# A change to a kernel

A Trainium2 kernel in raw Bass. Each change is traced through the code before it is run; then its result is given, and at the end why.

## The inputs

From the reference program:

~~~python
kernel_name = 'mk_gnn_preln_d1_gnn_r8_98e71b'
_drawn_inputs = setup_inputs
def setup_inputs(seed: int=0):
    np.random.seed(seed)
    _w = jnp.asarray
    def _rec_inputs():
        import jax
        import jax.numpy as jnp
        _gk = jax.random.key(seed)
        x = -0.0005121 + 1.001 * jax.random.normal(jax.random.fold_in(_gk, 1), (12500, 64), jnp.float32)
        _s = jax.random.randint(jax.random.fold_in(_gk, 2), (100000,), 0, 12500, jnp.int32)
        _d = jax.random.randint(jax.random.fold_in(_gk, 3), (100000,), 0, 12500, jnp.int32)
        _loop = jnp.arange(12500, dtype=jnp.int32)
        src = jnp.concatenate([_s, _d, _loop])
        dst = jnp.concatenate([_d, _s, _loop])
        _o = jnp.argsort(dst, stable=True)
        src = src[_o]
        dst = dst[_o]
        edge_weight1 = jax.random.uniform(jax.random.fold_in(_gk, 12), (212500, 1), jnp.float32, 0.0, 0.999999)
        return (x, src, dst, edge_weight1)
    x, src, dst, edge_weight1 = _rec_inputs()
    def _L0_gnn_setup():
        import jax, jax.numpy as jnp
        import numpy as np
        N_NODES = 6250
        N_EDGES = 100000
        NODE_NF = 64
        HIDDEN_NF = 128
        def _linear_params(key, fan_in, fan_out):
            kw, kb = jax.random.split(key)
            bound = 1.0 / np.sqrt(fan_in)
            W = jax.random.uniform(kw, (fan_in, fan_out), minval=-bound, maxval=bound, dtype=jnp.float32)
            b = jax.random.uniform(kb, (fan_out,), minval=-bound, maxval=bound, dtype=jnp.float32)
            return (W, b)
        key = jax.random.key(seed)
        ks = jax.random.split(key, 8)
        h = jax.random.normal(ks[0], (N_NODES, NODE_NF), dtype=jnp.float32)
        row = jax.random.randint(ks[1], (N_EDGES,), 0, N_NODES)
        col = jax.random.randint(ks[2], (N_EDGES,), 0, N_NODES)
        dist = jax.random.uniform(ks[3], (N_EDGES, 1), dtype=jnp.float32)
        eW1, eb1 = _linear_params(ks[4], 2 * NODE_NF + 1, HIDDEN_NF)
        eW2, eb2 = _linear_params(ks[5], HIDDEN_NF, HIDDEN_NF)
        nW1, nb1 = _linear_params(ks[6], HIDDEN_NF + NODE_NF, HIDDEN_NF)
        nW2, nb2 = _linear_params(ks[7], HIDDEN_NF, NODE_NF)
        return {'h': h, 'row': row, 'col': col, 'dist': dist, 'eW1': eW1, 'eb1': eb1, 'eW2': eW2, 'eb2': eb2, 'nW1': nW1, 'nb1': nb1, 'nW2': nW2, 'nb2': nb2}
    _L0_gnn_all = _L0_gnn_setup()
    _L0_gnn_in = {k: v for k, v in _L0_gnn_all.items() if k in ('eW1', 'eb1', 'eW2', 'eb2', 'nW1', 'nb1', 'nW2', 'nb2')}
    del _L0_gnn_all
    return {'x': x, 'src': src, 'dst': dst, 'edge_weight1': edge_weight1, 'L0_gnn_eW1': _L0_gnn_in['eW1'], 'L0_gnn_eb1': _L0_gnn_in['eb1'], 'L0_gnn_eW2': _L0_gnn_in['eW2'], 'L0_gnn_eb2': _L0_gnn_in['eb2'], 'L0_gnn_nW1': _L0_gnn_in['nW1'], 'L0_gnn_nb1': _L0_gnn_in['nb1'], 'L0_gnn_nW2': _L0_gnn_in['nW2'], 'L0_gnn_nb2': _L0_gnn_in['nb2']}
def setup_inputs(seed=0):
    import zlib
    import numpy as np
    out = dict(_drawn_inputs(seed))
    spreads = {}
    factors = {'edge_weight1': 43.543, 'L0_gnn_eb1': 2.706, 'L0_gnn_nb1': 4.602}
    for name, (base, spread) in spreads.items():
        noise = np.random.default_rng([zlib.crc32(name.encode()), seed]).standard_normal(out[name].shape)
        drawn = base * np.exp(spread * noise) if base else spread * noise
        out[name] = jnp.asarray(drawn.astype(out[name].dtype))
    for name, factor in factors.items():
        out[name] = (out[name] * factor).astype(out[name].dtype)
    return out
~~~

## The kernel

This version passes the check below. Parts that the changes do not touch are left out, as marked.

~~~python
import concourse.bass as bass
from concourse import mybir
from contextlib import ExitStack
N, NF, HF = 12500, 64, 128
E = 212500
P = 128
NB = (N + P - 1) // P
NPAD = NB * P
LAST = N - (NB - 1) * P
NBIN = NB + 1
C = 1664
LASTC = E - (P - 1) * C
GC = 4
SC = 32
NS = C // SC
LR = 4
R = 1 << LR
CHB = ((SC * P + NBIN * (R - 1)) // R + NBIN + P - 1) // P
# ... lines 19 to 33 stand in the diff
HC = SC // 2
# ... lines 35 to 38 left out
MARK = 0x4000
# ... lines 40 to 54 stand in the diff
    rows_d = rec_d[0:TRASH, :].rearrange("c (r w) -> (c r) w", w=4)
    q_d = nc.dram_tensor("q_d", (NPAD, HF), fp32).ap()
    hT_d = nc.dram_tensor("hT_d", (NF, NPAD + P), fp32).ap()
    u_d = nc.dram_tensor("u_d", (HF, NPAD), fp32).ap()
    with ExitStack() as ctx:
        def sb(name, shape, dt):
            return ctx.enter_context(nc.sbuf_tensor(name, shape, dt))
        def sem(name):
            return ctx.enter_context(nc.semaphore(name))
        iof = sb("iof", [P, P], fp32)
        iob = sb("iob", [P, P], bf16)
        pidx = sb("pidx", [P, 1], fp32)
        identf = sb("identf", [P, P], fp32)
        identb = sb("identb", [P, P], bf16)
        ones = sb("ones", [P, P], bf16)
# ... lines 70 to 81 stand in the diff
        W1ab = sb("W1ab", [NF, 2, HF], fp32)
        c_bc = sb("c_bc", [P, HF], fp32)
# ... lines 84 to 89 left out
        nb1c = sb("nb1c", [HF, 1], fp32)
# ... lines 91 to 97 left out
        AGG = BIG
# ... lines 99 to 103 left out
        AO = [part(o1 + k * GC * P // 2, GC * P // 2).bitcast(fp16).rearrange("p (c a) -> p c a", a=P) for k in range(4)]
        o1 += 2 * GC * P
        BV = [part(o1 + k * 4 * PW, 4 * PW).bitcast(fp16).rearrange("p (c n) -> p c n", n=PW) for k in range(3)]
# ... lines 107 to 109 left out
        HOT = SC * NBIN
        OHA = part(o1, HOT).bitcast(bf16)
        VTAIL = part(o1 + HOT, NPL * 5 * SC).bitcast(bf16)
        REC = [part(k * CW * 4, CW * 4) for k in range(4)]
# ... lines 114 to 119 stand in the diff
        NH = C // HC
# ... lines 121 to 124 left out
        HD = (NBIN + 15) // 16
# ... lines 126 to 155 left out
        GA = sb("GA", [P, 4 * U * HF], fp32)
        used = [0]
        def ga(shape, dt):
            o, used[0] = used[0], used[0] + shape[1]
            assert used[0] <= 4 * U * HF
            t = GA[:, o:o + shape[1]]
            return t if dt == fp32 else t.bitcast(dt)
# ... lines 163 to 171 left out
        SI = ga([P, NS], fp32)
# ... lines 173 to 178 stand in the diff
        PX = ga([P, 2 * SC], i32)
        MSK = ga([P, NJ], i32)
        BITS = ga([P, CB2], i32)
# ... lines 182 to 220 stand in the diff
            o1 += cols
            assert o1 <= 3584
            return ED[:, o1 - cols:o1]
        SIDE = [ed(R * 4) for k in range(4)]
        XI, SJ, S1, AIX = ed(NS + 1), ed(NS), ed(NS), ed(NS).bitcast(i32)
# ... lines 226 to 232 stand in the diff
        BTt = [ed(2 * P).bitcast(bf16) for k in range(2)]
        assert o1 <= 3072
        SELC = ED[:, CH // 2:CH // 2 + 4 * CW].bitcast(bf16).rearrange("p (c b) -> p c b", b=CW)
        assert CH // 2 + 4 * CW <= CH
        banks = [ctx.enter_context(nc.psum_tensor(f"bk{i}", [P, 512], fp32)) for i in range(8)]
        TRb = banks[4][:, 256:512].bitcast(bf16)
        PZ = [banks[2 + k][:, 0:PW] for k in range(2)]
        DZ = [banks[2 + k][:, PW:PW + 3 * CHB] for k in range(2)]
        XTb = banks[6][:, 256:512].bitcast(bf16)
        TPb = banks[0][:, :].bitcast(bf16)[:, 0:512]
# ... lines 243 to 256 stand in the diff
        NW = 12
        def blocks(g, engine):
# ... lines 259 to 264 stand in the diff
        OFF = 2 * NU + 6
        NSLOT = NR + NU
# ... lines 267 to 270 left out
        when = {x: n for n, x in enumerate(x for x in map(step, range(NSLOT)) if x)}
# ... lines 272 to 283 left out
        def flip_at(t):
            for d in (2, 3):
                if t % 2 == OFF % 2 and bits_at(t - d) is not None:
# ... lines 287 to 293 stand in the diff
                t0 = 24 + 30 * q
# ... lines 295 to 302 left out
        def stage_out(e, q):
            e.wait_ge(s["ht"], 2 * (q + 1))
            e.dma_start(hT_d[:, q * CB * P:(q + 1) * CB * P], HT[q % 2][:, :]).then_inc(s_hq[q % 2], 16)
            if q == NCH - 1:
                e.dma_start(hT_d[:, NPAD:NPAD + P], HT[q % 2][:, 0:P]).then_inc(s_hq[q % 2], 16)
# ... lines 308 to 313 stand in the diff
            w, rows = size(c)
            return t[c * 512:c * 512 + w, :].rearrange("(p j) f -> p (j f)", j=4)
        @block.sync
        def _(e):
# ... lines 318 to 351 left out
            for t in range(32, OFF + 8 * (NS + 2)):
# ... lines 353 to 359 left out
                if (t - OFF - 23) % 8 == 0 and 0 <= q < NS:
                    side(q)
# ... lines 362 to 409 stand in the diff
        def _(e):
            e.memset(SRC[:, LASTC:C], NB * P).then_inc(s["ms"], 1)
            e.memset(DST[:, LASTC:C], 0).then_inc(s["ms"], 1)
            e.memset(TWv[:, LASTC:C], 0.0).then_inc(s["ms"], 1)
# ... lines 414 to 419 left out
            e.memset(onef[:, :], 1.0).then_inc(s["io"], 1)
            e.memset(epsc[:, :], EPS).then_inc(s["ep"], 1)
            iv = INI.rearrange("p (r w) -> p r w", w=4)
            e.memset(INI, 0).then_inc(s["cst"], 1)
            e.wait_ge(s["cst"], 1)
# ... lines 425 to 431 stand in the diff
            e.memset(BITS[:, :], 0).then_inc(s["cst"], 1)
# ... lines 433 to 459 left out
            for v in range(8 * (NS + 2) + 4):
# ... lines 461 to 464 left out
                for q, c in ((v // 8 - 1, v % 8 - 4), (v // 8 - 2, v % 8 + 4)):
                    if 0 <= q < NS and 0 <= c < CHB:
# ... lines 467 to 485 stand in the diff
            def link(ins):
                own[0] += 1
                ins.then_inc(s_v, 1)
                e.wait_ge(s_v, own[0])
# ... lines 490 to 495 left out
            e.tensor_scalar(iw, iw, 13, MARK << 16, ALU.logical_shift_left, ALU.bitwise_or).then_inc(s["ini"], 1)
# ... lines 497 to 594 left out
            def values(n):
# ... lines 596 to 604 left out
                elif n == 3:
                    e.wait_ge(s["ed"], 48)
                    e.tensor_single_scalar(DST, DST, MARK, op=ALU.bitwise_or).then_inc(s["vp"], 1)
                elif n == 4:
                    e.tensor_scalar(T32, TWI, LOW, MARK, ALU.bitwise_and, ALU.bitwise_or).then_inc(s["vp"], 1)
                elif n == 5:
# ... lines 611 to 626 stand in the diff
                link(e.tensor_scalar(dd[:, :], dd[:, :], cl[:, 1:2], None, ALU.mult))
                link(e.scalar_tensor_tensor(out=dl[:, :], in0=SI[:, :], scalar=cl[:, 2:3], in1=dd[:, :],
                                            op0=ALU.mult, op1=ALU.add))
                e.sem_inc(s["df"], 1)
# ... lines 631 to 686 left out
            def indexed(q):
# ... lines 688 to 704 stand in the diff
                X = XC[q % 2]
                nx = sum(16 * (1 + (r == NCH - 1)) for r in range(q % 2, q + 1, 2))
# ... lines 707 to 711 left out
                e.sem_inc(s["xm"], 1)
                if q == NCH - 3:
                    e.memset(X[:, CB - 1, :], 0.0).then_inc(s["ms"], 1)
            def norm2(q, _):
                e.wait_ge(s["rt"], q + 1)
                link(e.reciprocal(st[:, 3, :], st[:, 3, :]))
                e.sem_inc(s["rcp"], 1)
            node = node_steps(((0, 0, norm1), (0, 3, norm2)))
            e.wait_ge(s["zero"], 16 * 16)
            for t in range(NR + OFF + 4):
                v = t - OFF
# ... lines 723 to 729 stand in the diff
                    differences()
                elif 6 <= t <= 18 and t % 2 == 0:
# ... lines 732 to 740 left out
                if v >= 8 and v % 8 == 3:
# ... lines 742 to 749 stand in the diff
# ... lines 750 to 760 left out
            link(e.tensor_copy(B2[:, :, :], b2s[:, 0:1, :].broadcast_to([P, U, HF])))
            link(e.memset(AGG[:, 16 * CW:NPAD], 0.0))
# ... lines 763 to 831 stand in the diff
                t = XR[c % 6][0:rows, :]
# ... lines 833 to 852 stand in the diff
            def warm(bank=7):
                e.matmul(banks[bank][:, :], ones[:, :],
                         ones[:, :].rearrange("p (a b) -> p a b", a=1).broadcast_to([P, 4, P]), start=True, stop=True)
            for k in range(20):
                warm()
            ring = (0, 1, 3, 5, 6, 7)
# ... lines 859 to 992 left out
            for t in range(NR + OFF + 4):
# ... lines 994 to 1012 left out
                if 0 <= v < NR:
# ... lines 1014 to 1030 stand in the diff
                e.wait_ge(s["oh"], g + 1)
                ge(e, s["oT"], g)
                for u in range(tiles(g)):
                    last = e.transpose(TPb[:, u * P:(u + 1) * P], OHb[k][:, u, :], identb[:, :])
                last.then_inc(s["tp"], 1)
            def mB(g, k):
                vs = blocks(g, mybir.EngineType.PE)
                e.wait_ge(s["oT"], g + 1)
                e.wait_ge(s["st"], g + 1)
# ... lines 1040 to 1046 stand in the diff
                last.then_inc(s["z1"], 1)
            def mC(g, k):
# ... lines 1049 to 1053 left out
                for u in range(n):
                    last = e.matmul(z[:, u * HF:(u + 1) * HF], E1[k % 2][:, u * P:(u + 1) * P], W2[:, :],
                                    start=False, stop=(u == n - 1))
                last.then_inc(s["z2"], 1)
            def mD(g, k):
# ... lines 1059 to 1061 left out
                for u in range(tiles(g)):
                    last = e.matmul(banks[6 + k % 2][:, u * P:(u + 1) * P], E2[k % 2][:, u * HF:(u + 1) * HF],
                                    OHf[k][:, u, :], start=True, stop=True)
# ... lines 1065 to 1071 stand in the diff
                e.matmul(banks[1][:, 0:P], nW1a[:, :], HU, start=True, stop=True).then_inc(s["um"], 1)
# ... lines 1073 to 1093 left out
                e.wait_ge(s["ad"], (FINAL + c) * U + tiles(FINAL + c) + 1)
# ... lines 1095 to 1129 left out
        def _(e):
# ... lines 1131 to 1231 left out
            def tcopy(g, k):
                e.wait_ge(s["tp"], g + 1)
                ge(e, s["z1"], g - 1)
                n = tiles(g) * P
                e.activation(OHT[k % 2][:, 0:n], TPb[:, 0:n], ACT.Copy).then_inc(s["oT"], 1)
                ge(e, s["ap"], g - 3)
                e.activation(OHf[k][:, 0:tiles(g), :], OHb[k][:, 0:tiles(g), :], ACT.Copy).then_inc(s["of"], 1)
            def silu1(g, k):
                e.wait_ge(s["z1"], g + 1)
                ge(e, s["z2"], g - 1)
                n = tiles(g) * P
                e.activation(E1[k % 2][:, 0:n], banks[2][:, 0:n], ACT.Silu, bias=eb1c[:, :]).then_inc(s["e1"], 1)
            def silu2(g, k):
                e.wait_ge(s["z2"], g + 1)
                ge(e, s["ap"], g - 1)
                n = tiles(g) * HF
                e.activation(E2[k % 2][:, 0:n], banks[4][:, 0:n], ACT.Silu).then_inc(s["e2"], 1)
            def load_h(i):
                e.dma_start(HU, hT_d[:, ds(i * P, P)]).then_inc(s["hl"], 16)
            def node_part(i):
                e.wait_ge(s["um"], i + 1)
# ... lines 1253 to 1304 stand in the diff
    import numpy as _np
# ... lines 1306 to 1317 left out
~~~

## The check

Each version is built for the chip and then run in the instruction-level simulator with its race detector on. The run must end, and the outputs must be finite and agree with the reference within bounds. A version can fail by a data race, a semaphore race, a deadlock, NaN or inf, wrong values, a read of memory that it has not written, or a refusal by the build. The simulator fills memory that was never written with NaN and refuses most reads of bytes that still belong to an earlier tile.

## Change 1, to the kernel above

~~~diff
--- before.py
+++ after.py
@@ -19,15 +19,24 @@
 CH = CHB * P
 CW = CHB * R
 U = 4
-NG = 440
-NT = NG * U
-TRASH = NT * P // R
+CPT = P // R
+NCK = E // R + NB
+NTL = (NCK + CPT - 1) // CPT
+NV = NTL + NB - 1
+NG = (NV + U - 1) // U
+BT16 = 16
+ND16 = (NTL + BT16 - 1) // BT16
+VR = 224
+NVR = (NV + VR - 1) // VR
+NFR = ((NTL + U - 1) // U + VR - 1) // VR
+RING = 256
+GR = 16
+TRASH = ND16 * BT16 * CPT
 SIDE0 = TRASH + NS * CH
-CPT = P // R
-assert E // R + NB * CPT <= NT * CPT
+assert NV == 1770 and NG == 443 and NTL == 1673
 NFC = N // 512
 LASTF = (N - NFC * 512) // 4
-assert NFC * 512 + 4 * LASTF == N and NG % 8 == 0
+assert NFC * 512 + 4 * LASTF == N
 EPS = 1e-5
 POSB = 13
 ND = 24 - POSB
@@ -40,15 +49,18 @@
 LOW = 0x1FFF
 ROWS = [2 * (j % NJ) + j // NJ for j in range(NBT)]
 CB2 = 16
-FINAL = (E // P + 3) // U
-TAIL = (FINAL + 1) // 8 * 8
 NF2 = NFC + 1
-assert (NG - 1) * U < E // P + NB <= NT and FINAL + NFC == NG - 1
+FINAL = NG - 1 - NFC
+TAIL = FINAL // 8 * 8
+def last_visit(b):
+    return (E // R + b) // CPT + b
+assert all(last_visit(min(4 * c + 3, NB - 1)) // U <= FINAL + c for c in range(NF2))
 def ge(eng, sem, val):
     if not isinstance(val, int) or val > 0:
         eng.wait_ge(sem, val)
 def gnn(nc, x, src, dst, ew, eW1, eb1, eW2, eb2, nW1, nb1, nW2, nb2, out):
     fp32, bf16, i32, fp16 = mybir.dt.float32, mybir.dt.bfloat16, mybir.dt.int32, mybir.dt.float16
+    i16 = mybir.dt.int16
     ALU, ACT, AX = mybir.AluOpType, mybir.ActivationFunctionType, mybir.AxisListType
     ds = bass.ds
     rec_d = nc.dram_tensor("rec_d", (SIDE0 + 4 * P, R * 4), fp32).ap()
@@ -70,12 +82,14 @@
         negb = sb("negb", [P, P], bf16)
         onef = sb("onef", [1, 1], fp32)
         Ls = sb("Ls", [P, P], bf16)
-        LATE = sb("LATE", [P, NT], i32)
+        LATE = sb("LATE", [P, 5 * NVR * VR // U], i32)
         BT = LATE[0:1, :]
+        VT = LATE[64:65, :]
+        FREE = LATE[96:97, :]
         LD = LATE[:, 0:ND * P // 2].bitcast(bf16).rearrange("p (k a) -> p k a", a=P)
         BK = LATE[:, ND * P // 2:(ND * P + C) // 2].bitcast(bf16)
         IO4 = LATE[:, (ND * P + C) // 2:(ND * P + C) // 2 + 2 * NBIN].bitcast(bf16).rearrange("p (b r) -> p b r", r=4)
-        assert (ND * P + C) // 2 + 2 * NBIN <= NT
+        assert (ND * P + C) // 2 + 2 * NBIN <= 5 * NVR * VR // U
         Um = sb("Um", [P, P], bf16)
         NMI = sb("NMI", [P, P], bf16)
         onesf = sb("onesf", [P, P], fp32)
@@ -114,6 +128,18 @@
         assert o1 + HOT + NPL * 5 * SC <= NPAD and 16 * CW <= C
         OHS = sb("OHS", [P, 2 * HOT], bf16)
         OH = [t.rearrange("p (u b r) -> p u b r", r=4, b=NBIN) for t in (OHA, OHS[:, :])]
+        MK = OHS[:, 3072:3072 + NVR * VR]
+        assert 3072 + NVR * VR <= 4864 and 4864 + 1024 <= 2 * HOT
+        oo = 0
+        def late(cols):
+            nonlocal oo
+            oo += 2 * cols
+            assert oo <= 3072
+            return OHS[:, oo - 2 * cols:oo].bitcast(fp32)
+        VM = [late(VR) for k in range(2)]
+        V1, V2 = late(VR // 2).bitcast(bf16), late(VR // 2).bitcast(bf16)
+        V3, VI = late(VR), late(VR).bitcast(i32)
+        WR, SH = late(P), late(P)
         TWv = P3all[:, 0:2 * C].bitcast(fp32)
         TWI = P3all[:, 0:2 * C].bitcast(i32)
         BKN, LO = (P3all[:, a * C:(a + 1) * C] for a in (2, 3))
@@ -173,6 +199,9 @@
         IDX = [ga([P, CHB], i32) for k in range(4)]
         cl = ga([P, 8], fp32)
         cli = ga([P, 1], i32)
+        vt = ga([P, 8], fp32)
+        vti = ga([P, 2], i32)
+        vtb = ga([P, 1], fp32).bitcast(bf16)
         POS = [ga([P, 2 * SC], fp32) for k in range(2)]
         PI = ga([P, 2 * SC], i32)
         PA = ga([P, 2 * SC], i32)
@@ -182,39 +211,42 @@
         SELR = ga([P, GC * P], fp32).bitcast(bf16).rearrange("p (h k a) -> p h k a", h=2, a=P)
         CB = 7
         NCH = NB // CB
-        XC = [sb(f"XC{j}", [P, CB, NF], fp32) for j in range(2)]
-        XM = sb("XM", [P, CB, NF], fp32)
-        SQ = sb("SQ", [P, CB, NF], fp32)
-        H = [sb(f"H{j}", [P, CB, NF], fp32) for j in range(2)]
+        XN = sb("XN", [P, 6 * CB * NF], fp32)
+        XC0, XC1, XM, SQ, H0, H1 = (XN[:, j * CB * NF:(j + 1) * CB * NF].rearrange("p (b f) -> p b f", f=NF)
+                                    for j in range(6))
+        XC, H = [XC0, XC1], [H0, H1]
         st = sb("st", [P, 4, CB], fp32)
         b2s = XM[:, 0:3, :].rearrange("p a f -> p (a f)").bitcast(bf16).rearrange("p (q f) -> p q f", f=HF)
         b2r = SQ[:, 0:2, :].rearrange("p a f -> p (a f)")
-        HT = [sb(f"HT{j}", [NF, CB * P], fp32) for j in range(2)]
+        HTa = [sb(f"HT{j}", [P, CB * P], fp32) for j in range(2)]
+        HT = [t[0:NF, :] for t in HTa]
         QSall = sb("QS", [P, 2 * CB * HF], fp32)
         QS = [QSall[:, j * CB * HF:(j + 1) * CB * HF].rearrange("p (b f) -> p b f", f=HF) for j in range(2)]
         T32 = QSall[:, 0:C].bitcast(i32)
         BG = 4
         RW = [sb(f"RW{k}", [P, BG * U, 4], fp32) for k in range(2)]
-        LI = [sb(f"LI{k}", [P, BG * U], i32) for k in range(2)]
-        EW = [sb(f"EW{k}", [P, BG * U], i32) for k in range(2)]
-        IX = [sb(f"IX{k}", [P, BG * U], i32) for k in range(2)]
+        IX = HTa[1][:, 0:RING].bitcast(i32)
+        EW = HTa[1][:, RING:2 * RING]
+        LI = HTa[1][:, 2 * RING:2 * RING + RING // 2].bitcast(bf16)
         LOWS = [sb(f"LOWS{k}", [P, BG * U], i32) for k in range(2)]
-        G = [GA[:, k * HF:(k + 1) * HF] for k in range(4 * U)]
+        G = [GA[:, k * HF:(k + 1) * HF] for k in range(GR)]
+        GV = [XN[:, 1536 + k * HF:1536 + (k + 1) * HF] for k in range(2 * U)]
+        assert 1536 + 2 * U * HF <= 6 * CB * NF and GR == 4 * U
         OHb = [OHS[:, k * 512:(k + 1) * 512].rearrange("p (u a) -> p u a", a=P) for k in range(4)]
         OHT = [OHS[:, 2048 + k * 512:2048 + (k + 1) * 512] for k in range(2)]
         ED = sb("ED", [P, 8 * 512], fp32)
         OHf = [ED[:, k * 512:(k + 1) * 512].rearrange("p (u a) -> p u a", a=P) for k in range(4)]
         E1 = [ED[:, (4 + k) * 512:(5 + k) * 512] for k in range(2)]
         E2 = [ED[:, (6 + k) * 512:(7 + k) * 512] for k in range(2)]
-        UR = [OHS[:, 3072 + k * 1024:3072 + (k + 1) * 1024].bitcast(fp32) for k in range(3)] + [sb("UR", [P, 512], fp32)]
+        UR = [OHS[:, 4864:5888].bitcast(fp32), HTa[0][:, P:P + 512], sb("UR", [P, 512], fp32)[:, :]]
         F1 = [QSall[:, HF + k * 512:HF + (k + 1) * 512] for k in range(3)]
         OT = [sb(f"OT{k}", [NF, 512], fp32) for k in range(2)]
-        XR = [t[:, 0:4, :].rearrange("p a f -> p (a f)") for t in (XC[0], XC[1], XM, SQ, H[0], H[1])]
+        XR = [XN[:, k * 256:(k + 1) * 256] for k in range(6)]
         IOJ = ED[:, 0:CH // 2].bitcast(fp16)
-        IR = (NT + 15) // 16
+        IR = ND16 * BT16 // 16
         INI = ED[:, 3072:3072 + IR * 4]
         DCI = ED[:, CH:CH + CHB]
-        IOT = ED[:, 3584:3584 + NG]
+        IOT, IO8 = ED[:, 3584:3584 + VR], ED[:, 3584 + VR:3584 + 2 * VR]
         o1 = CH + CHB
         def ed(cols):
             nonlocal o1
@@ -226,7 +258,6 @@
         ee3 = ed(NS * 3 // 2).bitcast(bf16).rearrange("p (s k) -> p s k", k=3)
         lT = ed(NS)
         MM = ed(CH // 2 + 1).bitcast(bf16)
-        MT = ed(256).bitcast(bf16)
         T16 = [ed(SC * CB2 // 2) for k in range(2)]
         T16b = [t.bitcast(bf16).rearrange("p (c j) -> p c j", j=CB2) for t in T16]
         T16i = [t.bitcast(i32).rearrange("p (c j) -> p c j", j=CB2 // 2) for t in T16]
@@ -243,14 +274,14 @@
         HU = HT[0][:, 0:P]
         US = QS[0][:, 0, :]
         names = ("hl um uc us fa es sp bt pk oq sm cs rr hc cst io w ms ed edc o1 f1 cc lb tl tb df dq m mb o2 p2 tt cm bo vw cb tr tc dc da co vp xs x8 xt sl bv a1 so mm dd dr up rec ai sd0 sd1 sd2 sd3 acc ix "
-                 "xm sq h t1 ht pq p1 r1 r2 p2c p3 rcp ep dk qc fin htd qd ini scat0 scat1 scat2 scat3 "
+                 "xm sq h t1 ht pq p1 r1 r2 p2c p3 rcp ep dk qc fin htd qd ini scat0 scat1 scat2 scat3 va vb arr free "
                  "oh st ad tp z1 z2 ap oT of e1 e2 zero var rt hd fz fu ft fc fo fd outs one").split()
         s = {n: sem("s_" + n) for n in names}
         s_x = [sem(f"s_x{j}") for j in range(2)]
         s_hq = [sem(f"s_hq{j}") for j in range(2)]
         s_rec = [sem(f"s_rec{k}") for k in range(2)]
-        s_g = [sem(f"s_g{k}") for k in range(4 * U)]
-        s_fx = [sem(f"s_fx{k}") for k in range(4)]
+        s_g = [sem(f"s_g{k}") for k in range(GR)]
+        s_fx = [sem(f"s_fx{k}") for k in range(3)]
         s_fy = [sem(f"s_fy{k}") for k in range(6)]
         s_out = [sem(f"s_out{k}") for k in range(6)]
         s_v = sem("s_v")
@@ -259,6 +290,12 @@
             return nc.values_load_multi_w_load_instructions(
                 BT[0:1, ds(g * U, U)], engines=[engine], min_val=0, max_val=(NB - 1) * P,
                 skip_runtime_bounds_check_because="BT is clipped to them when it is made")[1]
+        def visits(g):
+            vs = nc.values_load_multi_w_load_instructions(
+                VT[0:1, 5 * g:5 * g + 5], engines=[mybir.EngineType.DVE], min_val=0, max_val=NTL,
+                skip_runtime_bounds_check_because="they are tile numbers, clipped when they are made")[1]
+            return [nc.s_assert_within(v, 0, RING - 1, skip_runtime_bounds_check_because="a tile's place in the ring")
+                    for v in vs[0:U]] + [vs[U] & 2047]
         block = ctx.enter_context(nc.Block())
         NU = 2 * SC // GC
         NR = NS // 2 * NU
@@ -287,7 +324,7 @@
                     return bits_at(t - d)
             return None
         def tiles(g):
-            return E // P + NB - (NG - 1) * U if isinstance(g, int) and g == NG - 1 else U
+            return NV - (NG - 1) * U if isinstance(g, int) and g == NG - 1 else U
         def node_steps(parts):
             at = {}
             for q in range(NCH):
@@ -308,6 +345,9 @@
             e.wait_ge(s["qc"], CB * (q + 1))
             e.dma_start(q_d[q * CB * P:(q + 1) * CB * P, :].rearrange("(b p) f -> p b f", p=P),
                         QS[q % 2][:, :, :]).then_inc(s_hq[q % 2], 16)
+        def tile_groups():
+            return rows_d.rearrange("(g u p) w -> p g u w", p=P, u=BT16)
+        ONSP = NF2 - 6
         def size(c):
             return (512, P) if c < NFC else (4 * LASTF, LASTF)
         def nodes(t, c):
@@ -362,48 +402,24 @@
             for k in range(4):
                 e.wait_ge(s[f"scat{k}"], 16 * CHB * (NS // 4))
             e.wait_ge(s["acc"], 16 * (NS + 1))
-            rg = rows_d.rearrange("(g u p) w -> p g u w", p=P, u=BG * U)
-            def load_rec(i, k):
-                ge(e, s["ix"], i * 2 + (k - 1))
-                e.dma_start(RW[k][:, :, :], rg[:, ds(i * 2 + k, 1), :, :].rearrange("p a u w -> p (a u) w"))\
+            rg = tile_groups()
+            for k in range(2):
+                e.dma_start(RW[k][:, :, :], rg[:, k:k + 1, :, :].rearrange("p a u w -> p (a u) w"))\
                  .then_inc(s_rec[k], 16)
-            for k in range(2):
-                load_rec(0, k)
-            with e.Fori(1, TAIL // (2 * BG)) as i:
-                for k in range(2):
-                    load_rec(i, k)
-            def load_u(c):
-                ge(e, s["fd"], c - 3)
-                w, rows = size(c)
-                e.dma_start(UR[c % 4][:, 0:w], u_d[:, c * 512:c * 512 + w]).then_inc(s_fx[c % 4], 16)
-            def load_nodes(c):
-                if c >= 6:
-                    e.wait_ge(s_out[c % 6], 16 * (c // 6))
-                w, rows = size(c)
-                e.dma_start(XR[c % 6][0:rows, :], nodes(x, c)).then_inc(s_fy[c % 6], 16)
-            def store(c):
+            e.wait_ge(s["bt"], NVR + NFR)
+            last = (NTL - 1) // 4 - 4
+            for t in range(NTL):
+                e.wait_ge(s_g[t % GR], 16 * (t // GR + 1))
+                e.sem_inc(s["arr"], 1)
+                j = t // 4 - 2
+                if t % 4 == 3 and 0 <= j <= last:
+                    f = e.value_load(FREE[0:1, j:j + 1], min_val=1, max_val=NG)
+                    e.wait_ge(s["st"], f)
+                    e.sem_inc(s["free"], 1)
+            for c in range(ONSP, NF2):
                 e.wait_ge(s["fo"], c + 1)
                 w, rows = size(c)
                 e.dma_start(nodes(out, c), XR[c % 6][0:rows, :]).then_inc(s_out[c % 6], 16)
-            left = list(range(TAIL // BG, NG // BG))
-            for b in left[:2]:
-                load_rec(b // 2, b % 2)
-            e.wait_ge(s["us"], 16 * NB)
-            for c in range(4):
-                load_u(c)
-            for c in range(5):
-                load_nodes(c)
-            for b in left[2:5]:
-                load_rec(b // 2, b % 2)
-            for c in range(NF2):
-                if c + 4 < NF2:
-                    load_u(c + 4)
-                if c == 4:
-                    for b in left[5:]:
-                        load_rec(b // 2, b % 2)
-                store(c)
-                if c + 5 < NF2:
-                    load_nodes(c + 5)
             for k in range(6):
                 e.wait_ge(s_out[k], 16 * ((NF2 - 1 - k) // 6 + 1))
         @block.gpsimd
@@ -425,7 +441,8 @@
             e.iota(iv[:, :, 1:2].bitcast(i32), pattern=[[1, IR], [0, 1]], base=0, channel_multiplier=97,
                    allow_small_or_imprecise_dtypes=True).then_inc(s["io"], 1)
             for t, pat, b0, cm in ((SI[:, :], [[CH, NS]], TRASH, 0), (DCI, [[P, CHB]], 0, 1),
-                                   (SJ, [[0, NS // 4], [P, 4]], SIDE0, 1), (IOT, [[1, NG]], 0, 0), (IOJ, [[1, CH]], 0, 0), (IO4[:, :, :], [[1, NBIN], [0, 4]], 0, 0)):
+                                   (SJ, [[0, NS // 4], [P, 4]], SIDE0, 1), (IOT, [[1, VR]], 0, 0), (IOJ, [[1, CH]], 0, 0), (IO4[:, :, :], [[1, NBIN], [0, 4]], 0, 0),
+                                   (IO8, [[CPT, VR]], 0, 0)):
                 e.iota(t, pattern=pat, base=b0, channel_multiplier=cm,
                        allow_small_or_imprecise_dtypes=True).then_inc(s["io"], 1)
             e.memset(PWR, 0.0).then_inc(s["cst"], 1)
@@ -467,19 +484,15 @@
                         scatter(q, c)
             e.wait_ge(s_hq[0], 32 * (NCH // 2))
             e.wait_ge(s_hq[1], 32 * (NCH // 2) + 16)
-            def gather(g):
-                k = g % 4
-                for u in range(tiles(g)):
-                    if u == 0:
-                        ge(e, s["z1"], g - 3)
-                    if u == 2 and g + 1 < NG and (g + 1) % BG == 0:
-                        e.wait_ge(s["ix"], (g + 1) // BG + 1)
-                    e.indirect_dma_start(G[k % 4 * U + u], None, q_d,
-                                         bass.IndirectOffsetOnAxis(ap=IX[g // BG % 2][:, k * U + u:k * U + u + 1], axis=0))\
-                     .then_inc(s_g[k % 4 * U + u], 16)
             e.wait_ge(s["ix"], 1)
-            for g in range(NG):
-                gather(g)
+            for t in range(NTL):
+                if t % 4 == 0 and t >= GR:
+                    e.wait_ge(s["free"], t // 4 - 3)
+                if t % BT16 == BT16 - 2 and t // BT16 + 1 < ND16:
+                    e.wait_ge(s["ix"], t // BT16 + 2)
+                e.indirect_dma_start(G[t % GR], None, q_d,
+                                     bass.IndirectOffsetOnAxis(ap=IX[:, t % RING:t % RING + 1], axis=0))\
+                 .then_inc(s_g[t % GR], 16)
         @block.vector
         def _(e):
             own = [0]
@@ -611,16 +624,13 @@
                     link(e.tensor_scalar(TWI, TWI, 13, LOW, ALU.logical_shift_right, ALU.bitwise_and))
                 else:
                     e.tensor_single_scalar(TWI, TWI, MARK, op=ALU.bitwise_or).then_inc(s["vp"], 1)
-            def block_tiles():
-                link(e.tensor_scalar(cli[:, :], XI[:, NS:NS + 1], float(CPT), None, ALU.add))
-                link(e.tensor_single_scalar(cli[:, :], cli[:, :], 7 - LR, op=ALU.arith_shift_right))
-                link(e.tensor_scalar(cl[:, 4:5], cli[:, :], cl[:, 1:2], None, ALU.mult))
+            def block_chunks():
+                link(e.scalar_tensor_tensor(out=cl[:, 4:5], in0=XI[:, NS:NS + 1], scalar=1.0, in1=cl[:, 1:2],
+                                            op0=ALU.add, op1=ALU.mult))
                 e.sem_inc(s["tl"], 1)
             def addresses():
                 e.wait_ge(s["tb"], 1)
                 link(e.tensor_copy(cl[:, 5:6], banks[4][:, 0:1]))
-                link(e.tensor_tensor(cl[:, 6:7], cl[:, 5:6], cl[:, 4:5], ALU.add))
-                link(e.tensor_scalar(cl[:, 5:6], cl[:, 5:6], float(CPT), None, ALU.mult))
                 link(e.tensor_scalar(dd[:, :], XI[:, 0:NS], cl[:, 5:6], None, ALU.add))
                 e.tensor_copy(AIX, dd[:, :]).then_inc(s["ai"], 1)
                 link(e.tensor_tensor(dd[:, :], dd[:, :], lbT[:, :], ALU.subtract))
@@ -688,17 +698,54 @@
                 e.wait_ge(s["up"], q + 1)
                 e.scalar_tensor_tensor(out=IDX[q % 4][:, :], in0=dsum[:, :], scalar=1.0, in1=DCI,
                                        op0=ALU.mult, op1=ALU.add).then_inc(s["dr"], 1)
-            def tile_blocks(k, half):
-                if half == 0:
-                    if k:
-                        link(e.tensor_scalar(cl[:, 6:7], cl[:, 6:7], -float(NG), None, ALU.add))
-                    e.tensor_scalar(MT[0:NB, 0:NG], IOT[0:NB, :],
-                                    cl[0:NB, 6:7], None, ALU.is_ge).then_inc(s["m"], 1)
-                else:
-                    e.wait_ge(s["mb"], k + 1)
-                    link(e.tensor_scalar(BT[0:1, k * NG:(k + 1) * NG], banks[0][0:1, 0:NG],
-                                         float(NB - 1), float(HF), ALU.min, ALU.mult))
-                    e.sem_inc(s["bt"], 1)
+            FT, STR, VS, WX, WY, FS, RC = (vt[:, k:k + 1] for k in range(7))
+            def visit_starts():
+                link(e.tensor_copy(vti[:, 0:1], cl[:, 5:6]))
+                link(e.tensor_single_scalar(vti[:, 1:2], vti[:, 0:1], 7 - LR, op=ALU.arith_shift_right))
+                link(e.tensor_copy(FT, vti[:, 1:2]))
+                link(e.scalar_tensor_tensor(out=STR, in0=FT, scalar=float(CPT), in1=cl[:, 5:6],
+                                            op0=ALU.mult, op1=ALU.is_lt))
+                e.tensor_copy(vtb[:, 0:1], STR)
+                link(e.tensor_scalar(SH, iof[:, :], cl[:, 0:1], None, ALU.is_equal))
+                e.sem_inc(s["va"], 1)
+            def visit_weights():
+                e.wait_ge(s["vb"], 1)
+                e.scalar_tensor_tensor(out=VS, in0=banks[0][:, 0:1], scalar=FT, in1=STR, op0=ALU.add, op1=ALU.add)
+                e.scalar_tensor_tensor(out=WX, in0=STR, scalar=float(CPT), in1=banks[0][:, 1:2], op0=ALU.mult, op1=ALU.add)
+                e.scalar_tensor_tensor(out=WY, in0=STR, scalar=float(CPT), in1=cl[:, 4:5], op0=ALU.mult, op1=ALU.add)
+                e.tensor_scalar(FS, FT, -3.0, 0.25, ALU.add, ALU.mult)
+                e.tensor_copy(RC, cl[:, 3:4])
+                e.tensor_scalar(WR[:, 0:32], pidx[:, 0:1].broadcast_to([P, 32]), 1.0, float(HF), ALU.is_ge, ALU.mult)
+                link(e.tensor_copy(WR[:, 32:P], STR.broadcast_to([P, 96])))
+                reached_visits(0)
+            def reached_visits(k):
+                first = VS if k < NVR else FS
+                e.tensor_scalar(VM[k % 2][0:NB, :], IOT[0:NB, :], first[0:NB, :], None, ALU.is_ge).then_inc(s["m"], 1)
+                link(e.tensor_scalar(first, first, -float(VR), None, ALU.add))
+            def visit_tables(k):
+                e.wait_ge(s["mb"], k + 1)
+                o = k * VR
+                e.scalar_tensor_tensor(out=V1, in0=IO8, scalar=RC, in1=banks[1][:, 0:VR], op0=ALU.add, op1=ALU.is_ge)
+                link(e.scalar_tensor_tensor(out=V2, in0=IO8, scalar=RC, in1=banks[1][:, VR:2 * VR],
+                                            op0=ALU.add, op1=ALU.is_lt))
+                e.tensor_tensor(MK[:, o:o + VR], V1, V2, ALU.mult)
+                e.tensor_copy(BT[0:1, o:o + VR], banks[0][0:1, 0:VR])
+                link(e.scalar_tensor_tensor(out=V3[64:65, :], in0=banks[0][64:65, 0:VR], scalar=-1.0,
+                                            in1=IOT[64:65, :], op0=ALU.mult, op1=ALU.add))
+                link(e.tensor_scalar(VI[64:65, :], V3[64:65, :], float(o), float(NTL - 1), ALU.add, ALU.min))
+                to = VT[0:1, 5 * (o // U):5 * ((o + VR) // U)].rearrange("p (g k) -> p g k", k=U + 1)
+                of = VI[64:65, :].rearrange("p (g k) -> p g k", k=U)
+                e.tensor_single_scalar(to[:, :, 0:U], of, RING - 1, op=ALU.bitwise_and)
+                e.tensor_scalar(to[:, :, U:U + 1], of[:, :, U - 1:U], 1.0, None, ALU.add)
+                link(e.tensor_scalar(RC, RC, float(CPT * VR), None, ALU.add))
+                e.sem_inc(s["bt"], 1)
+            def free_tables(k):
+                e.wait_ge(s["mb"], NVR + k + 1)
+                link(e.scalar_tensor_tensor(out=V3[96:97, :], in0=IOT[96:97, :], scalar=float(U),
+                                            in1=banks[0][96:97, 0:VR], op0=ALU.mult, op1=ALU.add))
+                link(e.tensor_scalar(VI[96:97, :], V3[96:97, :], float(U * VR * k + 7), None, ALU.add))
+                link(e.tensor_single_scalar(FREE[0:1, k * VR:(k + 1) * VR], VI[96:97, :], 2, op=ALU.arith_shift_right))
+                e.sem_inc(s["bt"], 1)
             def bc(t):
                 return t.rearrange("p (b f) -> p b f", f=1).broadcast_to([P, CB, NF])
             def norm1(q, _):
@@ -723,7 +770,7 @@
                 if t < NSLOT and step(t):
                     ranks(*step(t))
                 if t == 0:
-                    block_tiles()
+                    block_chunks()
                 elif t == 2:
                     addresses()
                 elif t == 4:
@@ -742,8 +789,19 @@
                     indexed(v // 8 - 1)
                 if 0 <= v < NR and v % 8 == 1:
                     reached(v // 8)
-                if NSLOT < t <= NSLOT + 12 and (t - NSLOT - 1) % 3 < 2:
-                    tile_blocks((t - NSLOT - 1) // 3, (t - NSLOT - 1) % 3)
+                if t == NSLOT + 1:
+                    e.wait_ge(s["io"], 13)
+                    visit_starts()
+                elif t == NSLOT + 3:
+                    visit_weights()
+                elif t >= NSLOT + 5 and (t - NSLOT - 5) % 2 == 0 and (t - NSLOT - 5) // 2 < NVR + NFR:
+                    k = (t - NSLOT - 5) // 2
+                    if k + 1 < NVR + NFR:
+                        reached_visits(k + 1)
+                    if k < NVR:
+                        visit_tables(k)
+                    else:
+                        free_tables(k - NVR)
                 for f, q, b in node.get(t, ()):
                     f(q, b)
             e.wait_ge(s["w"], 16 * 11)
@@ -763,69 +821,55 @@
             for k in range(4):
                 e.wait_ge(s[f"scat{k}"], 16 * CHB * (NS // 4))
             e.memset(AGG[:, 0:16 * CW], 0.0).then_inc(s["ad"], 1)
-            def decode(j, k, n, used=None):
+            def decode(j):
+                k, o = j % 2, j % GR * BT16
                 raw = RW[k].bitcast(i32)
-                e.wait_ge(s_rec[k], n * 16 + 16)
-                if used is not None:
-                    e.wait_ge(s["oh"], used)
-                    e.wait_ge(s["st"], used)
+                half = RW[k].rearrange("p u w -> p (u w)").bitcast(i16).rearrange("p (u w) -> p u w", w=8)
+                e.wait_ge(s_rec[k], 16 * (j // 2 + 1))
                 e.tensor_scalar(LOWS[k][:, :], raw[:, :, 2], 13, LOW, ALU.logical_shift_right, ALU.bitwise_and)\
                  .then_inc(s["dk"], 1)
-                e.tensor_scalar(LI[k][:, :], raw[:, :, 0], 19, 19, ALU.logical_shift_right, ALU.logical_shift_left)
+                e.tensor_single_scalar(LI[:, o:o + BT16].bitcast(i16), half[:, :, 1], 0x7FF8, op=ALU.bitwise_and)
                 e.wait_ge(s["dk"], j * 2 + 1)
                 e.scalar_tensor_tensor(out=LOWS[k][:, :], in0=raw[:, :, 3], scalar=LOW << 13, in1=LOWS[k][:, :],
                                        op0=ALU.bitwise_and, op1=ALU.bitwise_or).then_inc(s["dk"], 1)
-                e.tensor_scalar(IX[k][:, :], raw[:, :, 1], 13, MARK - 1, ALU.logical_shift_right, ALU.bitwise_and)
+                e.tensor_scalar(IX[:, o:o + BT16], raw[:, :, 1], 13, MARK - 1, ALU.logical_shift_right, ALU.bitwise_and)
                 e.wait_ge(s["dk"], j * 2 + 2)
-                e.scalar_tensor_tensor(out=EW[k][:, :], in0=raw[:, :, 0], scalar=13, in1=LOWS[k][:, :],
+                e.scalar_tensor_tensor(out=EW[:, o:o + BT16].bitcast(i32), in0=raw[:, :, 0], scalar=13, in1=LOWS[k][:, :],
                                        op0=ALU.logical_shift_left, op1=ALU.bitwise_or).then_inc(s["ix"], 1)
-            def build(g, k, j=None):
-                if j is not None:
-                    e.wait_ge(s["ix"], j + 1)
+            def build(g, lo):
+                if g % BG == 0:
+                    e.wait_ge(s["ix"], min(ND16, g // BG + 1))
                 ge(e, s["tp"], g - 3)
                 ge(e, s["of"], g - 3)
-                li = LI[k // BG][:, :].bitcast(fp32)
                 for u in range(tiles(g)):
-                    w = k % BG * U + u
-                    ins = e.tensor_scalar(OHb[k % 4][:, u, :], iob[:, :], li[:, w:w + 1], None, ALU.is_equal)
+                    v = g * U + u
+                    ins = e.tensor_scalar(OHb[g % 4][:, u, :], iob[:, :], LI[:, ds(lo[u], 1)], MK[:, v:v + 1],
+                                          ALU.is_equal, ALU.mult)
                 ins.then_inc(s["oh"], 1)
-            def weigh(i, k):
-                ew = EW[k // BG][:, :].bitcast(fp32)
-                for u in range(tiles(i * 8 + k)):
-                    w = k % BG * U + u
-                    e.wait_ge(s_g[k % 4 * U + u], i * 32 + (k // 4 * 16 + 16))
-                    ins = e.scalar_tensor_tensor(out=G[k % 4 * U + u], in0=c_bc[:, :], scalar=ew[:, w:w + 1],
-                                                 in1=G[k % 4 * U + u], op0=ALU.mult, op1=ALU.add)
+            def weigh(g, lo):
+                ge(e, s["z1"], g - 1)
+                e.wait_ge(s["arr"], lo[U])
+                for u in range(tiles(g)):
+                    ins = e.scalar_tensor_tensor(out=GV[g % 2 * U + u], in0=c_bc[:, :], scalar=EW[:, ds(lo[u], 1)],
+                                                 in1=GA[:, ds(lo[u] % GR * HF, HF)], op0=ALU.mult, op1=ALU.add)
                 ins.then_inc(s["st"], 1)
-            def add(g, k):
+            def add(g, at):
                 e.wait_ge(s["ap"], g + 1)
-                vs = blocks(g, mybir.EngineType.DVE)
-                for u, v in enumerate(vs[0:tiles(g)]):
+                for u in range(tiles(g)):
                     e.wait_ge(s["ad"], g * U + (u + 1))
-                    e.tensor_tensor(AGG[:, ds(v, P)], banks[6 + k % 2][:, u * P:(u + 1) * P],
-                                    AGG[:, ds(v, P)], ALU.add).then_inc(s["ad"], 1)
-            decode(0, 0, 0)
-            decode(1, 1, 0)
-            build(0, 0, 0)
-            for k in range(8):
-                build(k + 1, (k + 1) % 8, (k + 1) // BG if (k + 1) % BG == 0 else None)
-                weigh(0, k)
-                if k >= 2:
-                    add(k - 2, k % 4)
-                if k % BG == BG - 1:
-                    decode(2 + k // BG, k // BG, 1, k + 1)
-            with e.Fori(1, TAIL // 8) as i:
-                for k in range(8):
-                    build(i * 8 + (k + 1), (k + 1) % 8, i * 2 + (k + 1) // BG if (k + 1) % BG == 0 else None)
-                    weigh(i, k)
-                    add(i * 8 + (k - 2), k % 4)
-                    if k % BG == BG - 1:
-                        decode(i * 2 + (2 + k // BG), k // BG, i + 1, i * 8 + (k + 1))
+                    e.tensor_tensor(AGG[:, ds(at[u], P)], banks[6 + g % 2][:, u * P:(u + 1) * P],
+                                    AGG[:, ds(at[u], P)], ALU.add).then_inc(s["ad"], 1)
+            e.wait_ge(s["t1"], NCH)
+            e.wait_ge(s_hq[1], 32 * (NCH // 2) + 16)
+            decode(0)
+            decode(1)
+            now = visits(0)
+            build(0, now)
             def hidden(c):
                 w, rows = size(c)
                 e.wait_ge(s["fz"], c + 1)
-                e.wait_ge(s_fx[c % 4], 16 * (c // 4 + 1))
-                u = UR[c % 4][:, 0:w]
+                e.wait_ge(s_fx[c % 3], 16 * (c // 3 + 1))
+                u = UR[c % 3][:, 0:w]
                 e.tensor_tensor(u, banks[1][:, 0:w], u, ALU.add).then_inc(s["fa"], 1)
             def finish(c):
                 w, rows = size(c)
@@ -833,20 +877,22 @@
                 e.wait_ge(s_fy[c % 6], 16 * (c // 6 + 1))
                 e.wait_ge(s["ft"], c + 1)
                 e.tensor_tensor(t, banks[5][0:rows, 0:4 * NF], t, ALU.add).then_inc(s["fo"], 1)
-            for g in range(TAIL, FINAL + NF2 + 6):
+            for g in range(FINAL + NF2 + 6):
                 c = g - FINAL
                 if 0 <= c - 4 < NF2:
                     hidden(c - 4)
+                then = visits(g + 1) if g + 1 < NG else None
                 if g + 1 < NG:
-                    build(g + 1, (g + 1) % 8, (g + 1) // BG if (g + 1) % BG == 0 else None)
+                    build(g + 1, then)
                 if g < NG:
-                    weigh(g // 8, g % 8)
-                if g - 2 < NG:
-                    add(g - 2, (g - 2) % 4)
-                if g % BG == BG - 1 and g // BG + 2 < NG // BG:
-                    decode(g // BG + 2, g // BG % 2, g // (2 * BG) + 1, g + 1)
+                    weigh(g, now)
+                if 0 <= g - 2 < NG:
+                    add(g - 2, blocks(g - 2, mybir.EngineType.DVE))
+                if g % BG == BG - 1 and g // BG + 2 < ND16:
+                    decode(g // BG + 2)
                 if 0 <= c - 6 < NF2:
                     finish(c - 6)
+                now = then
         @block.tensor
         def _(e):
             e.wait_ge(s["io"], 5)
@@ -1014,17 +1060,26 @@
                     matchrow(v)
                 if t == NSLOT:
                     e.wait_ge(s["tt"], len(when))
-                if v - 2 < NR and t >= NSLOT:
+                if v - 2 < NR and NSLOT <= t < NSLOT + 4:
                     warm(1)
                     warm(1)
                 if 0 <= v - 2 < NR and (v - 2) % 8 == 7:
                     chunks((v - 2) // 8)
-                if NSLOT < t <= NSLOT + 12 and (t - NSLOT - 1) % 3 == 0:
-                    k = (t - NSLOT - 1) // 3
+                if t == NSLOT + 2:
+                    e.wait_ge(s["va"], 1)
+                    e.matmul(banks[0][:, 0:1], Ls[0:NB, :], vtb[0:NB, 0:1], start=True, stop=True)
+                    e.matmul(banks[0][:, 1:2], SH[0:NB, :], cl[0:NB, 4:5], start=True, stop=True).then_inc(s["vb"], 1)
+                elif t >= NSLOT + 4 and (t - NSLOT - 4) % 2 == 0 and (t - NSLOT - 4) // 2 < NVR + NFR:
+                    k = (t - NSLOT - 4) // 2
                     e.wait_ge(s["m"], k + 1)
-                    e.matmul(banks[0][0:1, 0:NG], ones[0:NB, 0:1],
-                             MT[0:NB, 0:NG],
-                             start=True, stop=True).then_inc(s["mb"], 1)
+                    ge(e, s["bt"], k)
+                    for j in range(4):
+                        warm(0)
+                    m = VM[k % 2][0:NB, :]
+                    if k < NVR:
+                        for j, w in enumerate((vt[0:NB, 3:4], vt[0:NB, 4:5])):
+                            e.matmul(banks[1][:, j * VR:(j + 1) * VR], w.broadcast_to([NB, P]), m, start=True, stop=True)
+                    e.matmul(banks[0][:, 0:VR], WR[0:NB, :], m, start=True, stop=True).then_inc(s["mb"], 1)
                 for f, q, b in node.get(t, ()):
                     f(q, b)
             def mA(g, k):
@@ -1040,7 +1095,7 @@
                 ge(e, s["e1"], g)
                 for u, v in enumerate(vs[0:tiles(g)]):
                     z = banks[2][:, u * P:(u + 1) * P]
-                    e.matmul(z, G[k * U + u], identf[:, :], is_transpose=True, start=True, stop=False)
+                    e.matmul(z, GV[k % 2 * U + u], identf[:, :], is_transpose=True, start=True, stop=False)
                     for q in range(3):
                         last = e.matmul(z, P3[q][:, ds(v, HF)], OHT[k % 2][:, u * P:(u + 1) * P],
                                         start=False, stop=(q == 2))
@@ -1065,7 +1120,7 @@
                 last.then_inc(s["ap"], 1)
             e.wait_ge(s["p3"], NB)
             e.wait_ge(s["qc"], NB)
-            e.wait_ge(s["bt"], 4)
+            e.wait_ge(s["bt"], NVR + NFR)
             def node_part(i):
                 e.wait_ge(s["hl"], i * 16 + 16)
                 ge(e, s["uc"], i)
@@ -1253,52 +1308,66 @@
                 ge(e, s["us"], i * 16)
                 e.activation(US, banks[1][:, 0:P], ACT.Copy).then_inc(s["uc"], 1)
                 e.wait_ge(s["uc"], i + 1)
-                e.dma_start(u_d[:, ds(i * P, P)], US).then_inc(s["us"], 16)
+                e.dma_start(u_d[:, i * P:(i + 1) * P], US).then_inc(s["us"], 16)
                 load_h(i + 1)
+            rg = tile_groups()
+            def load_rec(j):
+                e.wait_ge(s["ix"], j - 1)
+                e.dma_start(RW[j % 2][:, :, :], rg[:, j:j + 1, :, :].rearrange("p a u w -> p (a u) w"))\
+                 .then_inc(s_rec[j % 2], 16)
+            def load_u(c):
+                ge(e, s["fd"], c - 2)
+                w, rows = size(c)
+                e.dma_start(UR[c % 3][:, 0:w], u_d[:, c * 512:c * 512 + w]).then_inc(s_fx[c % 3], 16)
+            def load_nodes(c):
+                if c >= 6:
+                    e.wait_ge(s_out[c % 6], 16 * (c // 6))
+                w, rows = size(c)
+                e.dma_start(XR[c % 6][0:rows, :], nodes(x, c)).then_inc(s_fy[c % 6], 16)
+            def store(c):
+                e.wait_ge(s["fo"], c + 1)
+                w, rows = size(c)
+                e.dma_start(nodes(out, c), XR[c % 6][0:rows, :]).then_inc(s_out[c % 6], 16)
             e.wait_ge(s["w"], 16 * 11)
             e.wait_ge(s_hq[0], 32 * (NCH // 2))
             e.wait_ge(s_hq[1], 32 * (NCH // 2) + 16)
             load_h(0)
-            for k in range(4):
-                tcopy(k, k)
-                if k:
-                    silu2(k - 1, k - 1)
-                silu1(k, k)
-                if k == 0:
-                    node_part(0)
-            for lo, hi in ((1, NB), (NB, TAIL // 4)):
-                with e.Fori(lo, hi) as i:
-                    for k in range(4):
-                        g = i * 4 + k
-                        tcopy(g, k)
-                        silu2(i * 4 + (k - 1), (k - 1) % 4)
-                        silu1(g, k)
-                        if k == 0 and hi == NB:
-                            node_part(i)
-            e.wait_ge(s["hl"], 16 * (NB + 1))
-            e.wait_ge(s["us"], 16 * NB)
+            load_rec(2)
             def silu3(c):
                 w, rows = size(c)
                 e.wait_ge(s["fa"], c + 1)
                 ge(e, s["fu"], c - 2)
-                e.activation(F1[c % 3][:, 0:w], UR[c % 4][:, 0:w], ACT.Silu, bias=nb1c[:, :]).then_inc(s["fd"], 1)
+                e.activation(F1[c % 3][:, 0:w], UR[c % 3][:, 0:w], ACT.Silu, bias=nb1c[:, :]).then_inc(s["fd"], 1)
             def columns(c):
                 w, rows = size(c)
                 e.wait_ge(s["fu"], c + 1)
                 ge(e, s["ft"], c - 1)
                 e.activation(OT[c % 2][:, 0:w], banks[3][0:NF, 0:w], ACT.Identity, bias=nb2c[:, :]).then_inc(s["fc"], 1)
-            for g in range(TAIL, FINAL + NF2 + 5):
+            for g in range(FINAL + NF2 + 7):
                 c = g - FINAL
                 if g < NG:
                     tcopy(g, g % 4)
-                if g - 1 < NG:
+                if 0 <= g - 1 < NG:
                     silu2(g - 1, (g - 1) % 4)
                 if g < NG:
                     silu1(g, g % 4)
+                if g % 4 == 0 and g // 4 < NB:
+                    node_part(g // 4)
+                if g % 4 == 1 and g // 4 + 3 < ND16:
+                    load_rec(g // 4 + 3)
+                if c == 0:
+                    e.wait_ge(s["hl"], 16 * (NB + 1))
+                    e.wait_ge(s["us"], 16 * NB)
+                if 0 <= c - 2 < NF2:
+                    load_u(c - 2)
+                if 0 <= c - 3 < NF2:
+                    load_nodes(c - 3)
                 if 0 <= c - 4 < NF2:
                     silu3(c - 4)
                 if 0 <= c - 5 < NF2:
                     columns(c - 5)
+                if 0 <= c - 7 < ONSP:
+                    store(c - 7)
 _INS = ["x", "src", "dst", "edge_weight1", "L0_gnn_eW1", "L0_gnn_eb1", "L0_gnn_eW2", "L0_gnn_eb2",
         "L0_gnn_nW1", "L0_gnn_nb1", "L0_gnn_nW2", "L0_gnn_nb2"]
 def kernel(**inputs):
~~~

### Trace

1. The hunks, in order.
- Constants: NG 440→443; new NTL, NV, ND16, NVR, NFR, RING, GR. TRASH, FINAL and TAIL are recomputed.
- LATE is resized. VT (partition 64) and FREE (partition 96) are added. MK, VM, V1, V2, V3, VI, WR and SH overlay OHS. vt, vti and vtb are in GA.
- XC/XM/SQ/H are merged into XN. IX/EW/LI become rings in HTa[1]. GV is in XN. UR has three slots, one in HTa[0].
- IOT is shortened, IO8 is added and MT is removed. New semaphores are va, vb, arr, free. visits() is new.
- Sync gets arrival and free counting. Pool gathers per tile.
- DVE gets the visit tables, masked one-hots, and dynamic weigh and add.
- PE gets the vb matmuls and the table matmuls on banks 0 and 1.
- ACT is unrolled and takes load_rec, load_u, load_nodes and the first stores.

2. Constants.
- NB=98, CHB=4, CH=512, CPT=8, NCK=13281+98=13379, NTL=1673, NV=1770, NG=443, ND16=105, NVR=8, NFR=2.
- TRASH=105·16·8=13440, above NCK. The INI cover is 128·105·16=215040 rows, equal to 13440·16.
- NF2=25, FINAL=418, TAIL=416. The assert at c=0 gives (13284//8+3)//4=415≤418. At c=24 it gives 1769//4=442≤442. The build asserts hold.

3. Overlay space.
- late(): VM 896, V1 and V2 448, V3 and VI 896, WR and SH 512, total 2752≤3072.
- MK spans 3072..4864 and UR[0] 4864..5888, inside 6336.
- LATE has 2240 columns, and VT needs 448·5=2240.
- GV spans 1536..2560 in 2688 columns. XR ends at 1536.
- INI ends at 3492 and IO8 at 4032 of 4096.
All of it fits.

4. Does the visit arithmetic hold?
- FT=s>>3, STR=(8·FT<s). VS=FT+shared starts up to and including b, which is the first visit of block b.
- WX sums to s_b+8·shared and WY to the block's end+8·shared, against 8v+RC. The mask is therefore the chunk range of the block.
- This needs cl[:,0:1]=p+1 and cl[:,3:4]=p>>4. The lines that fill them are left out.
- WR columns 0..31 count 128 per block after block 0, so BT reaches at most 97·128=12416, the bound in blocks().
- WR columns 32..127 carry STR. Row 64 gives v−shared, clipped to 1672, and the fifth entry is at most 1673, so `& 2047` is harmless.
- Visits past the end use the unclipped number in the mask, so MK is 0.

5. Table pipeline timing.
- NR=416, OFF=38, NSLOT=432, and the loop ends at t=457. PE table steps are t=436..454 and DVE's t=437..455, ten each.
- k=0: reached_visits(0) at t=435 increments m to 1. PE then runs and increments mb to 1. DVE writes VM[1] before it waits for mb.
- k=1: PE waits for m≥2 and bt≥1, so bank 0 and bank 1 are rewritten only after DVE has read them.
- VM[k%2] is rewritten by reached_visits(k+2), after mb≥k+1 in visit_tables(k).
- warm(1) now stops at t=435, before bank 1 carries a table. warm(0) follows `ge(e, s["bt"], k)`.
- At k=0 warm(0) follows m≥1, which comes after the link that ends visit_weights, so its bank 0 reads are over.
- Whether chunks() or the node steps touch banks 0 or 1 there is on lines left out.

6. Is the OHS overlay written while OH[1] is still read? The OH readers are left out. No printed line shows a conflict.

7. Does wait io 13 resolve? Gpsimd's list grows by one iota. Part of the count is left out, so it stays unverified.

8. Records.
- Sync loads j=0 and 1. ACT load_rec(2) waits for ix≥1, and load_rec(3) at g=1 waits for ix≥2. Both come from the initial decodes.
- At g=5 load_rec(4) waits for ix≥3, from decode(2) at DVE g=3. Record 2 was loaded before ACT's group loop.
- Last: decode(104) at g=411; load_rec(104) at g=405. decode waits for 16·(j//2+1), and each reload of RW[j%2] waits for decode(j−2). The order closes.

9. Ring reuse.
- decode(j) at g=4j−5 overwrites tiles 16j−256..16j−241.
- The oldest tile visited at that g is at least 4g−97=16j−117. build(g+1) is newer still.
- IX is read by gathers. weigh's arr wait shows tiles up to 16j−117 have landed, so the overwritten offsets are no longer needed.

10. Gather slots.
- Tile t=16 waits for free≥1. Sync gives it at t=11 (j=0) once st≥FREE[0]. FREE=(4j+count+7)>>2 is the last visit's group plus one, and is at least 1.
- Could sync block what DVE needs? Group f−1 reaches at most tile 4j+6, so it needs arr≤4j+7. Sync has already posted 4j+12.
- Middle: t=800 waits for free≥197, that is quad 196, released at sync t=795, before sync waits for 800.
- Last: t=1672 waits for free≥415, and j=0..414 gives 415.
- Gather t=16j−2 waits for decode(j) at g=4j−5, whose tiles are at most 16j−17. No cycle results.
- Each s_g has one gather in flight, since free follows sync's own wait, so its counts are unambiguous.

11. GV and XN.
- weigh(g) waits for z1≥g−1, so the matmuls of g−2 are over. PE reads `GV[k % 2 * U + u]` with k%2=g%2.
- The old contents (SQ, H) are covered by `e.wait_ge(s["t1"], NCH)`. b2r ends at column 1472.

12. IX/EW/LI in HTa[1]. Stored hT is covered by the s_hq[1] wait to 240. That count also includes the q_d stores, which wait for qc, so PE's q products are done. Whether P3's products read HT on their own is left out.

13. Operand legality.
- LI and MK are both bf16 [P,1] scalars. The Trainium skill's page on Vector scalar operands lets a pointer scalar have its own dtype provided that both share one.
- The LI mask 0x7FF8 on the high half replaces a 13-bit shift pair and drops only the sign, while the code carries 0x4000. Both fit.
- VT, VI, V3 and bank rows all start at partition 64, FREE's at 96, so no quadrants mix.
- The VM matmuls use fp32 with fp32; the Ls one uses bf16 with bf16.

14. Tail.
- load_u(c') needs fd≥c'−2. At the iteration that loads c+2, silu3(c−1) has already run.
- load_nodes(6) at c=9 needs store(0), issued at c=7. load_nodes(24) at c=27 needs store(18) at c=25.
- Sync stores 19..24 after fo. s_out[1] is ordered, since load_nodes(19) waited for 48.
- store(c) on ACT at c+7 waits for finish(c), at DVE c+6, which needs columns(c) at ACT c+5 and silu2 already issued.
- hl reaches 16·99, from load_h(0..98). ACT reaches c=31, DVE c=30.

15. ad: the memset gives 1. add(g) waits for 4g+u+1, and PE's tail wait (FINAL+c)·4+tiles+1 matches, with tiles(442)=2. Registers per group are few (two sets of five plus four), though their allocation is not printed.

16. Weighing. No printed line breaks. The riskiest new access is weigh's dynamic read of GA beside Pool's gathers, closed by `e.wait_ge(s["arr"], lo[U])` and by free behind st. The residual risk lies in unseen cl columns, the io count and the OHS readers. The forecast is that the version passes.

Verdict before the run: it passes the check (chance of passing: 76 in 100).

### Result

The version failed with a data race.

~~~text
RaceCondition: Single-core race (core 0)
WRITE(GA) without proper synchronization with prior op READ(GA) which is DVE instruction #1425, but this WRITE is only synchronized with DVE instructions through #1424.
Prior Instruction I-17932 : DVE TensorScalarPtr wait:S[s_v]>=223 out=[dt.float32@OHS_set:[[3168, 98], [1, 224]]] in=[dt.float32@ED_set+3584:[[4096, 98], [1, 224]], dt.float32@GA_set+547:[[2048, 98], [1, 1]]] op0=AluOpType.is_ge reverse0=False op1=AluOpType.bypass reverse1=False apply_transpose=False is_tensor_scalar_addr=False is_scalar_tensor_tensor=False is_tensor_tensor_scan=False negate_second_output=False  update:S[s_m]++1
Current Instruction I-17933 : DVE TensorScalarPtr out=[dt.float32@GA_set+547:[[2048, 128], [1, 1]]] in=[dt.float32@GA_set+547:[[2048, 128], [1, 1]], -224] op0=AluOpType.add reverse0=False op1=AluOpType.bypass reverse1=False apply_transpose=False is_tensor_scalar_addr=False is_scalar_tensor_tensor=False is_tensor_tensor_scan=False negate_second_output=False  update:S[s_v]++1
~~~

## Trying a fix

The prior READ is the comparison in `reached_visits`, DVE instruction #1425, which takes `first` as its per-partition scalar from GA column 547 and writes `VM`. The current WRITE, I-17933, is the next line, which subtracts 224 from that same column. The comparison waits for s_v at 223 and raises only `s["m"]`; no DVE wait follows, so the write is ordered only through #1424. The added `link` waits after the subtraction, too late to protect the read. The new `reached_visits` set this off. One repair is to make DVE wait until comparison k has completed before changing `first`. `s["m"]` already counts those completions, so a wait for k+1 suffices for both `VS` and `FS`. The updates of `RC` already follow a linked read.

~~~diff
--- before.py
+++ after.py
@@ -722,4 +722,5 @@
                 first = VS if k < NVR else FS
                 e.tensor_scalar(VM[k % 2][0:NB, :], IOT[0:NB, :], first[0:NB, :], None, ALU.is_ge).then_inc(s["m"], 1)
+                e.wait_ge(s["m"], k + 1)
                 link(e.tensor_scalar(first, first, -float(VR), None, ALU.add))
             def visit_tables(k):
~~~

Each of the ten comparisons raises `s["m"]` once, so k+1 is met exactly when comparison k has finished, and the subtraction can no longer overtake its scalar read. DVE waits only on its own earlier instruction, so no cycle or new count arises. The run already got past the `io` wait. What remains is a hidden fault later on: the overlays in `HTa[1]` and `XN`, the dynamic reads, or the unrolled tail. A pass is more likely than not. Chance of passing: 66 in 100.

The patched version passed the check.

The pass confirms that the added wait closes the reported race and that the `io` count, the overlays and the tail meet the check; the patched version was not run on a chip. The patch cures the fault: each subtraction now follows its comparison. It adds one wait in each of ten calls and keeps the whole change.

## Why change 1 failed

The rule comes from the message: here the later DVE write needs a wait or an explicit drain covering the earlier DVE read of the same bytes. Before the change, the wait for `mb` stood between the two.

Chip: not run. The Trainium skill's VectorE page measures stale same-engine reads after writes, while the pair here is a write after a read, and its TensorE page calls VectorE's queue strict FIFO, so harm is unclear.

The trace in hindsight. Step 5 went wrong by omission. It followed m, mb, bt and the banks across engines, but never looked at the two adjacent DVE instructions inside `reached_visits`.

The removed `tile_blocks` shows the missing protection: its update of `cl[:, 6:7]` by -NG came in the next `half == 0` call, after the `half == 1` call between them had run `e.wait_ge(s["mb"], k + 1)`, and PE had waited for m before raising mb. The change moved the update directly behind the compare and so lost that round trip.

Step 16's "No printed line breaks" is therefore false, and the dynamic read of GA that it ranked riskiest is not what the message names. Of its residual risks, the patched version's pass bore out none.

To carry over. When a change moves a write next to an earlier instruction of the same engine that reads the same bytes, a pointer scalar included, check that the engine passes a wait or an explicit drain between the two that covers the completion of that read. The wait may be direct, as in the patch, or go through another engine, as with `m` and `mb` before the change. An increment that no wait of the writing engine follows up before the write, or a wait placed after the write, does not count for the checker.
